# A change to a kernel

A Trainium2 kernel in raw Bass. Each change is traced through the code before it is run; then its result is given, and at the end why.

## The inputs

The reference program's inputs, by name, type and shape:

~~~text
L0_attn_x: float32 [8, 256, 128]
L0_attn_Wz: float32 [128, 128]
L0_attn_bz: float32 [128]
L0_attn_Wza: float32 [128, 128]
L0_attn_bza: float32 [128]
L0_attn_Wy: float32 [128, 128]
L0_attn_by: float32 [128]
L0_attn_Wya: float32 [128, 128]
L0_attn_bya: float32 [128]
L0_attn_norm_w: float32 [128]
L0_attn_lc_re: float32 [128]
L0_attn_lc_im: float32 [128]
L0_ffn_router_w: float32 [8, 128]
L0_ffn_rg: float32 [8, 128, 512]
L0_ffn_ru: float32 [8, 128, 512]
L0_ffn_rd: float32 [8, 512, 128]
L0_ffn_sg: float32 [128, 1024]
L0_ffn_su: float32 [128, 1024]
L0_ffn_sd: float32 [1024, 128]
L1_attn_W_attn: float32 [128, 384]
L1_attn_b_attn: float32 [384]
L1_attn_W_proj: float32 [128, 128]
L1_attn_b_proj: float32 [128]
L1_ffn_w1_w: float32 [512, 128]
L1_ffn_w1_s: float32 [512]
L1_ffn_w2_w: float32 [512, 128]
L1_ffn_w2_s: float32 [512]
L1_ffn_h1_w: float32 [512, 512]
L1_ffn_h1_s: float32 [512]
L1_ffn_h2_w: float32 [512, 512]
L1_ffn_h2_s: float32 [512]
L1_ffn_w3_w: float32 [128, 512]
L1_ffn_w3_s: float32 [128]
L2_attn_w_r: float32 [128, 128]
L2_attn_w_k: float32 [128, 128]
L2_attn_w_v: float32 [128, 128]
L2_attn_w_g: float32 [128, 128]
L2_attn_w_o: float32 [128, 128]
L2_attn_time_maa_k: float32 [128]
L2_attn_time_maa_v: float32 [128]
L2_attn_time_maa_r: float32 [128]
L2_attn_time_maa_g: float32 [128]
L2_attn_time_decay: float32 [16]
L2_attn_time_faaaa: float32 [16]
L2_attn_ln_g: float32 [128]
L2_attn_ln_b: float32 [128]
L2_ffn_wg_red: float32 [16, 128]
L2_ffn_wg: float32 [8, 16]
L2_ffn_w1: float32 [8, 128, 512]
L2_ffn_b1: float32 [8, 512]
L2_ffn_w2: float32 [8, 512, 128]
L2_ffn_b2: float32 [8, 128]
L3_attn_W: float32 [128, 384]
L3_ffn_w_gate: float32 [128, 8]
L3_ffn_w1: float32 [8, 128, 256]
L3_ffn_w3: float32 [8, 128, 256]
L3_ffn_w2: float32 [8, 256, 128]
~~~

## The kernel

This version passes the check below. Parts that the changes do not touch are left out, as marked.

~~~python
import math
from contextlib import ExitStack
import concourse.bass as bass
from concourse import mybir
F32 = mybir.dt.float32
BF16 = mybir.dt.bfloat16
I32 = mybir.dt.int32
U32 = mybir.dt.uint32
ALU = mybir.AluOpType
ACT = mybir.ActivationFunctionType
AX_X = mybir.AxisListType.X
P = 128
B, SEQ = 8, 256
N = B * SEQ
T = 512
NT = N // T
NTOK = N // P
SPT = T // SEQ
E = 8
CAP = int(1.25 * N / E)
H, HD = 16, 8
HID0, SH0 = 512, 1024
# ... lines 23 to 25 left out
EPS_LN = 1e-5
EPS_RMS = 1e-6
EPS_GN = 1e-5 * 64
EPS_GATE = 1e-4
EPS_F32 = 1.1920928955078125e-07
NEG = -1e30
DOWN = 2.0 ** -16
MATS = ["z0", "za0", "y0", "ya0", "q1", "qs1", "k1", "ks1", "v1", "p1",
        "r2", "k2", "v2", "g2", "o2", "q3", "k3", "v3"]
COLS = [("bz", 1), ("bza", 1), ("by", 1), ("bya", 1), ("norm_w", 1), ("lc_re", 1), ("lc_im", 1),
# ... lines 36 to 40 left out
TABS = [("ones_d", P), ("ident", P), ("dec_c", SEQ), ("dec_s", SEQ), ("gro_c", SEQ), ("gro_s", SEQ),
# ... lines 42 to 45 left out
def offsets(items):
    at, out = 0, {}
    for name, n in items:
        out[name] = (at, n)
        at += n
    return out, at
COL_AT, COL_N = offsets(COLS)
TAB_AT, TAB_N = offsets(TABS)
class Steps:
    def __init__(self, sem, names, turns=1, base=0):
        self.sem, self.names, self.base = sem, {n: k + 1 for k, n in enumerate(names)}, base
        self.per = len(names)
        self.end = base + turns * self.per
    def at(self, name, turn=0):
        return turn * self.per + (self.base + self.names[name])
    def turn_end(self, turn=0):
        return turn * self.per + (self.base + self.per)
def build(nc, d):
    ctx = ExitStack()
    with ctx:
        def sb(name, shape, dt=F32):
            return ctx.enter_context(nc.sbuf_tensor(name, shape, dt))
        def sem(name):
            return ctx.enter_context(nc.semaphore(name))
# ... lines 70 to 76 left out
        wb = sb("wb", [P, 5632])
        work = sb("work", [P, 19968])
        rt = work[:, 10240:11520].rearrange("p (a b) -> p a b", b=NTOK * E)
        ps = ctx.enter_context(nc.psum_tensor("ps", [P, 8, T], F32))
        def mat(name):
            k = MATS.index(name)
            return mats[:, k * P:(k + 1) * P]
        def col(name, k=0, rows=P):
            return cols[0:rows, COL_AT[name][0] + k:COL_AT[name][0] + k + 1]
        def colv(name, rows=P):
            a, n = COL_AT[name]
            return cols[0:rows, a:a + n]
        def tab(name, rows=P):
            a, n = TAB_AT[name]
            return tabs[0:rows, a:a + n]
        def tabseq(name):
            return tab(name).rearrange("p (o s) -> p o s", o=1).broadcast_to([P, SPT, SEQ])
        def two(ap):
            return ap.rearrange("p (o s) -> p o s", s=SEQ)
        identb, causalb, upto, onesb = [bft[:, k * P:(k + 1) * P] for k in range(4)]
        ident = tab("ident")
        def tile(ap, i):
            return ap[:, bass.ds(i * T, T)]
        def bank(k):
            return ps[:, k, :] if isinstance(k, int) else ps[:, bass.ds(k, 1), :].rearrange("p o t -> p (o t)")
        ld_x, ld_small, ld_w0, ld_w1, ld_w23, stored = [sem(n) for n in
            ("ld_x", "ld_small", "ld_w0", "ld_w1", "ld_w23", "stored")]
        met = {n: sem(f"met_{n}") for n in ("pe", "act", "dve")}
        passed = {n: [0] for n in met}
        def meet(name, eng):
            passed[name][0] += 1
            eng.drain().then_inc(met[name], 1)
            for other in met:
                if other != name:
                    eng.wait_ge(met[other], passed[name][0])
        s = {}
        started = []
        def steps(key, names, turns=1, after=None):
            if after is None:
                s[key] = Steps(sem(key), names, turns, 1)
                started.append(s[key].sem)
            else:
                s[key] = Steps(s[after].sem, names, turns, s[after].end)
            return s[key]
# ... lines 121 to 131 left out
        def ln_pe(L, eng):
            a, b = s[f"ln{L}_pe1"], s[f"ln{L}_pe2"]
            with eng.Fori(0, NT) as i:
                eng.matmul(bank(i), tab("ones_d"), tile(x, i), start=True, stop=True).then_inc(a.sem, 1)
            with eng.Fori(0, NT) as i:
                q = s[f"ln{L}_act1"]
                eng.wait_ge(q.sem, q.at("sq", i))
                eng.matmul(bank(i + 4), tab("ones_d"), tile(ln_sq, i), start=True, stop=True).then_inc(b.sem, 1)
            meet("pe", eng)
        def ln_dve(L, eng):
            a, b = s[f"ln{L}_dve1"], s[f"ln{L}_dve2"]
            with eng.Fori(0, NT) as i:
                q = s[f"ln{L}_pe1"]
                eng.wait_ge(q.sem, q.at("mean", i))
                eng.tensor_tensor(tile(xn, i), tile(x, i), bank(i), ALU.subtract).then_inc(a.sem, 1)
            with eng.Fori(0, NT) as i:
                q = s[f"ln{L}_act3"]
                eng.wait_ge(q.sem, q.at("rstd", i))
                eng.tensor_tensor(tile(xn, i), tile(xn, i), tile(ln_rs, i), ALU.mult).then_inc(b.sem, 1)
            meet("dve", eng)
# ... lines 152 to 168 left out
        EPSV = [EPS_LN, EPS_RMS, EPS_GN, EPS_F32]
        def eps_ap(v):
            k = EPSV.index(v)
            return epst[:, k:k + 1]
# ... lines 173 to 286 left out
        R = {k: rt[:, n, :].rearrange("p (t e) -> p t e", e=E) for n, k in enumerate(
# ... lines 288 to 291 left out
        Q = {k: rk[:, n, :] for n, k in enumerate(
# ... lines 293 to 300 left out
        XT = {0: 16384, 2: 16640, 3: 16384}
        xtok = {L: work[:, a:a + N] for L, a in XT.items()}
        xsq = work[:, 0:N]
        NTILES = {2: 24, 3: 39}
        assert NTILES[2] >= (N + E * (P - 1)) // P and NTILES[3] >= (2 * N + E * (P - 1)) // P
        SLOTS = {0: E * CAP, 2: (NTILES[2] + 3) * P, 3: (NTILES[3] + 3) * P}
        xg = {L: nc.dram_tensor(f"xg{L}", (SLOTS[L], P), F32, kind="Internal").ap() for L in SLOTS}
        yg = {L: nc.dram_tensor(f"yg{L}", (SLOTS[L] + P if L == 0 else NTILES[L] * P, P), F32, kind="Internal").ap()
# ... lines 309 to 312 left out
        CH = {0: 2, 2: 1, 3: 2}
        GOT = {0: work[:, 14336:18432], 2: wa[:, 0:2048], 3: wa[:, 0:4096]}
        zeros = work[:, 19456:19968]
        ZEROS = {L: -(-SLOTS[L] // T) + (L == 0) for L in SLOTS}
        zeros_made = sem("zeros_made")
        def chunk0(table, c):
            return table[c * T:(c + 1) * T, :].rearrange("(a p) d -> p a d", p=P)
        def chunk0_sb(ap, c):
            return ap[:, c * T:(c + 1) * T].rearrange("p (a d) -> p a d", d=P)
        def bce(ap):
            return ap.rearrange("p (t o) -> p t o", o=1).broadcast_to([P, NTOK, E])
# ... lines 324 to 328 left out
        DVE_R = {
# ... lines 330 to 335 left out
        PE_R = {0: [f"t{g}" for g in range(6)] + ["cnt"], 2: ["nrm", "wc"] + [f"t{g}" for g in range(6)] + ["cnt"],
                3: [f"t{g}" for g in range(6)] + ["cnt"]}
        ACT_R = {0: [f"q{g}" for g in range(NTOK)] + ["log", "rms", "e2"], 2: ["sqw", "root", "e2"], 3: ["e2"]}
# ... lines 339 to 342 left out
        TW = P + E
        wc = sb("wc", [P, E])
        def group(g):
            return range(3 * g, min(3 * g + 3, NTOK))
# ... lines 347 to 387 left out
        def r_dve(L, eng):
            st, pe, ac = s[f"r{L}_dve"], s[f"r{L}_pe"], s[f"r{L}_act"]
            n = [0]
            def did(ins, name):
                ins.then_inc(st.sem, 1)
                n[0] += 1
                assert st.names[name] == n[0], (L, name, n[0])
                eng.wait_ge(st.sem, st.at(name))
# ... lines 396 to 415 left out
            def best(lg, names, m, oh):
                did(eng.tensor_reduce(Q[m], lg, AX_X, ALU.max), names[0])
                did(eng.tensor_tensor(R["eq"], lg, bce(Q[m]), ALU.is_equal), names[1])
                did(eng.tensor_tensor(R["eq"], R["eq"], code, ALU.mult), names[2])
                did(eng.tensor_reduce(Q["cm"], R["eq"], AX_X, ALU.max), names[3])
                did(eng.tensor_tensor(R[oh], R["eq"], bce(Q["cm"]), ALU.is_equal), names[4])
            best(R["lg"], best1, "m1", "oh1")
            if L == 2:
                did(eng.tensor_copy(selb[:, :], flat["oh1"]), "sel")
                did(eng.tensor_tensor(R["eq"], R["lg"], bce(Q["m1"]), ALU.subtract), "lgm")
            else:
                did(eng.scalar_tensor_tensor(out=R["lg2"], in0=R["oh1"], scalar=NEG, in1=R["lg"],
                                             op0=ALU.mult, op1=ALU.add), "lg2")
                best(R["lg2"], best2[1:], "m2", "oh2")
                did(eng.tensor_tensor(selb[:, :], flat["oh1"], flat["oh2"], ALU.add), "sel")
                did(eng.tensor_tensor(Q["d"], Q["m2"], Q["m1"], ALU.subtract), "d")
            eng.wait_ge(pe.sem, pe.at("cnt"))
            e_t = lambda ap: ap.rearrange("p (e t) -> p e t", t=NTOK)
            did(eng.tensor_copy(e_t(flat["tt"]), ps[:, 6, P:2 * P].rearrange("p (t e) -> p e t", e=E)), "tt")
            did(eng.tensor_tensor_scan(inc[:, 0, :], tab("keep_t"), flat["tt"], 0.0, ALU.mult, ALU.add), "inc")
            did(eng.tensor_tensor(inc[:, 1, :], inc[:, 0, :], flat["tt"], ALU.subtract), "exc")
            did(eng.tensor_tensor(R["cum"], ps[:, 6, 0:P].rearrange("p (t e) -> p t e", e=E),
                                  inc[:, 1, :].rearrange("p (e t) -> p t e", t=NTOK), ALU.add), "cum")
            def of_choice(k, what, name, out):
                oh = R[f"oh{k}"]
                did(eng.tensor_tensor(R["t2"], oh, R[what], ALU.mult), name[0])
                did(eng.tensor_reduce(out, R["t2"], AX_X, ALU.add), name[1])
# ... lines 443 to 453 left out
            else:
# ... lines 455 to 461 left out
                did(eng.tensor_tensor_scan(c["end"], one8[:, :], c["nt"], 0.0,
                                           ALU.mult, ALU.add), "end")
                did(eng.tensor_tensor(c["st"], c["end"], c["nt"], ALU.subtract), "st")
                did(eng.tensor_scalar(c["base"], c["st"], float(P), -1.0, ALU.mult, ALU.add), "base")
                ctmp = xn1[0:1, 0:42 * E].rearrange("p (t e) -> p t e", e=E)
# ... lines 467 to 496 left out
        def scatter(L, eng):
            dv = s[f"r{L}_dve"]
            eng.wait_ge(dv.sem, dv.end)
            eng.wait_ge(zeroed[L], 16 * ZEROS[L])
            for k in range(CH[L]):
                for t in range(NTOK):
                    eng.indirect_dma_start(xg[L], bass.IndirectOffsetOnAxis(ap=slots[:, k, t:t + 1], axis=0),
                                           xtok[L][:, t * P:(t + 1) * P], None, bounds_check=SLOTS[L] - 1,
                                           oob_is_err=False).then_inc(scattered[L], 16)
        def gather(L, eng):
            rows = yg[L].shape[0]
            if L == 0:
                eng.wait_ge(yg0_stored, 16 * NCH0)
            else:
                for k in range(3):
                    eng.wait_ge(s[f"x{L}_stored{k}"].sem, 16 * TURNS[L] + 1)
            for k in range(CH[L]):
                for t in range(NTOK):
                    eng.indirect_dma_start(GOT[L][:, k * N + t * P:k * N + (t + 1) * P], None, yg[L],
                                           bass.IndirectOffsetOnAxis(ap=slots[:, k, t:t + 1], axis=0),
                                           bounds_check=rows - 1, oob_is_err=False).then_inc(gathered[L], 16)
        for L in (0, 2, 3):
# ... lines 519 to 521 left out
        def b_act(L, eng):
            st = s[f"b{L}_act"]
            eng.wait_ge(gathered[L], 16 * NTOK * CH[L])
            for t in range(NTOK):
                g = GOT[L][:, t * P:(t + 1) * P]
                eng.activation(g, g, ACT.Copy, scale=Q["w1"][:, t:t + 1]).then_inc(st.sem, 1)
            meet("act", eng)
        def b_dve(L, eng):
# ... lines 530 to 542 left out
        def b_pe(L, eng):
            st, ac, dv = s[f"b{L}_pe"], s[f"b{L}_act"], s[f"b{L}_dve"]
            for t in range(NTOK):
                if CH[L] == 2:
                    eng.wait_ge(dv.sem, dv.at(f"m{t}"))
                else:
                    eng.wait_ge(ac.sem, ac.at(f"a{t}"))
                mm = eng.transpose(ps[:, t // 4, (t % 4) * P:(t % 4 + 1) * P], GOT[L][:, t * P:(t + 1) * P], ident)
                if t % 4 == 3:
                    mm.then_inc(st.sem, 1)
            meet("pe", eng)
        SW0 = 3 * E * HID0
        NS = SH0 // P
# ... lines 556 to 582 left out
        def sf0_act(eng):
            st, pe, dv = s["sf0_act"], s["sf0_pe"], s["sf0_dve"]
            eng.preload_act_table(ACT.Silu)
            with eng.Fori(0, NT) as i:
                for k in range(NS):
                    eng.wait_ge(pe.sem, pe.at(f"g{k}", i))
                    if k >= 2:
                        eng.wait_ge(dv.sem, dv.at(f"h{k - 2}", i))
                    eng.activation(sf_sg[k % 2], bank(k % 2), ACT.Silu).then_inc(st.sem, 1)
            meet("act", eng)
        def sf0_dve(eng):
            st, pe, ac = s["sf0_dve"], s["sf0_pe"], s["sf0_act"]
            with eng.Fori(0, NT) as i:
                for k in range(NS):
                    eng.wait_ge(pe.sem, pe.at(f"u{k}", i))
                    eng.wait_ge(ac.sem, ac.at(f"s{k}", i))
                    if k >= 3:
                        eng.wait_ge(pe.sem, pe.at(f"d{k - 3}", i))
                    eng.tensor_tensor(sf_h[k % 3], sf_sg[k % 2], bank(2 + k % 2), ALU.mult).then_inc(st.sem, 1)
                eng.wait_ge(pe.sem, pe.at(f"d{NS - 1}", i))
                eng.tensor_tensor(tile(x, i), tile(x, i), bank(6), ALU.add).then_inc(st.sem, 1)
            meet("dve", eng)
# ... lines 605 to 629 left out
        def ef0_sync(eng):
            ac = s["ef0_act"]
            eng.wait_ge(scattered[0], 16 * NTOK * CH[0])
            for c in range(NCH0):
                eng.dma_start(chunk0_sb(xin0, c), chunk0(xg[0], c)).then_inc(xg0_loaded, 16)
            for c in range(NCH0):
                eng.wait_ge(ac.sem, ac.at(f"out{c}"))
                eng.dma_start(chunk0(yg[0], c), chunk0_sb(xin0, c)).then_inc(yg0_stored, 16)
        def ef0_pe(eng):
            st, ac, dv = s["ef0_pe"], s["ef0_act"], s["ef0_dve"]
            def turn_tiles(c, src, name):
                for n in range(4):
                    a = c * T + n * P
                    mm = eng.transpose(ps[:, 6 + c % 2, n * P:(n + 1) * P], src[:, a:a + P], ident)
                mm.then_inc(st.sem, 1)
            eng.wait_ge(xg0_loaded, 16 * NCH0)
# ... lines 646 to 674 left out
        def ef0_act(eng):
            st, pe, dv = s["ef0_act"], s["ef0_pe"], s["ef0_dve"]
            for c in range(NCH0):
                eng.wait_ge(pe.sem, pe.at(f"in{c}"))
                eng.activation(xgT[:, c * T:(c + 1) * T], bank(6 + c % 2), ACT.Copy).then_inc(st.sem, 1)
            for k in range(NK0 + 3):
                if k < NK0:
# ... lines 682 to 685 left out
                for c in outs0.get(k, []):
                    eng.wait_ge(pe.sem, pe.at(f"out{c}"))
                    eng.activation(xin0[:, c * T:(c + 1) * T], bank(6 + c % 2), ACT.Copy).then_inc(st.sem, 1)
            meet("act", eng)
        def ef0_dve(eng):
# ... lines 691 to 704 left out
        TURNS = {2: NTILES[2] // 3, 3: NTILES[3] // 3}
        EW = {2: 2 * HID2 + P, 3: 3 * HID3}
        EBASE = {2: 0, 3: E * (2 * HID2 + P)}
        NBX = {2: HID2 // P, 3: HID3 // P}
        slot_mem = [work[:, 6144 + k * 1408:6144 + (k + 1) * 1408] for k in range(3)]
        x_w = [m[:, 0:512] for m in slot_mem]
        x_h = [m[:, 512:1024] for m in slot_mem]
        x_T = [m[:, 1024:1152] for m in slot_mem]
        x_sg = [m[:, 1024 + 128:1408] for m in slot_mem]
        x_in = [work[:, 18688 + k * P:18688 + (k + 1) * P] for k in range(3)]
        x_out = [work[:, 19072 + k * P:19072 + (k + 1) * P] for k in range(3)]
        x_b1 = [work[:, 11400 + k * 4:11404 + k * 4] for k in range(3)]
        T_BANK, Y_BANK = [0, 6, 7], [4, 5, 4]
        XO = ["g0", "g1", "y0", "g2", "y1", "y2"]
        for L in (2, 3):
            steps(f"x{L}_pe", XO, TURNS[L])
            steps(f"x{L}_turned", ["t0", "t1", "t2"], TURNS[L] + 1)
            steps(f"x{L}_act", ["a0", "a1", "a2"] if L == 3 else ["a0", "r1", "k1", "a1", "r2", "k2", "a2", "r3", "k3"],
                  TURNS[L])
            steps(f"x{L}_ready", ["r0", "r1", "r2"], TURNS[L] + 1)
            steps(f"x{L}_dve", ["h0", "h1", "y0", "h2", "y1", "y2"] if L == 3
                  else ["y0", "r1", "k1", "y1", "r2", "k2", "y2"], TURNS[L])
            for k in range(3):
                steps(f"x{L}_loaded{k}", ["l"] * 1)
                steps(f"x{L}_stored{k}", ["l"] * 1)
        assert TURNS[2] == B
        parts2 = wb[:, 4352:5120].bitcast(BF16).rearrange("p (m n t) -> p m n t", m=2, n=3)
        left2 = wb[:, 5120:5376]
        pd2 = {nm: nc.dram_tensor(f"parts2_{nm}", (n, P, N), BF16, kind="Internal").ap()
               for nm, n in (("r", 5), ("k", 3))}
        steps("parts2_out", ["l"])
        def part2(eng, n, m, i):
            seq = bass.ds(i * SEQ, SEQ)
            src = work[:, bass.ds(i * SEQ + 2048 * m, SEQ)] if m or n == 0 else left2
            return eng.activation(parts2[:, m, n, :], src, ACT.Copy)
        def parts2_sync(eng, i):
            ac = s["x2_act"]
            eng.wait_ge(ac.sem, ac.at("k3", i))
            for nm, m, lo, hi in (("r", 0, 0, 3), ("r", 0, 3, 5), ("k", 1, 0, 3)):
                eng.dma_start(pd2[nm][lo:hi, :, bass.ds(i * SEQ, SEQ)].rearrange("n c t -> c n t"),
                              parts2[:, m, 0:hi - lo, :]).then_inc(s["parts2_out"].sem, 16)
        def experts_of(eng, j):
            v = eng.value_load(etab[0:1, bass.ds(j, 1) if not isinstance(j, int) else slice(j, j + 1)],
                               min_val=0, max_val=E ** 3 - 1)
            return [v % E, v // E % E, v // (E * E)]
        def weights_at(L, e):
            return e * EW[L] + EBASE[L]
        def x_sync(L, eng):
            pe, tn, dv = s[f"x{L}_pe"], s[f"x{L}_turned"], s[f"x{L}_dve"]
            ld = [s[f"x{L}_loaded{k}"].sem for k in range(3)]
            sd = [s[f"x{L}_stored{k}"].sem for k in range(3)]
            def load(t, k):
                eng.dma_start(x_in[k], xg[L][bass.ds(t * P, P), :]).then_inc(ld[k], 16)
            def store(t, k):
                eng.dma_start(yg[L][bass.ds(t * P, P), :], x_out[k]).then_inc(sd[k], 16)
            eng.wait_ge(scattered[L], 16 * NTOK * CH[L])
            for k in range(3):
                load(k, k)
            for k in range(3):
                eng.wait_ge(tn.sem, tn.at(f"t{k}"))
                load(3 + k, k)
            with eng.Fori(0, TURNS[L] - 1) as i:
# ... lines 767 to 778 left out
        def x_pe(L, eng):
# ... lines 780 to 782 left out
            def turn(k, j):
                eng.wait_ge(ld[k], j * 16 + 17)
                eng.transpose(ps[:, T_BANK[k], 0:P], x_in[k], ident).then_inc(tn.sem, 1)
            def first(k, i):
                eng.wait_ge(rd.sem, rd.at(f"r{k}", i))
                for n in range(4):
                    mm = eng.matmul(ps[:, 1 + k, n * P:(n + 1) * P], x_w[k][:, n * P:(n + 1) * P], x_T[k],
                                    start=True, stop=True)
                mm.then_inc(st.sem, 1)
            def second(k, i, at):
                q, nm = (ac, f"a{k}") if L == 2 else (dv, f"h{k}")
                eng.wait_ge(ld_w23, 16)
                eng.wait_ge(q.sem, q.at(nm, i))
                eng.wait_ge(dv.sem, dv.at("y0", i) if k == 2 else i * dv.per + dv.base)
                for n in range(nb):
                    mm = eng.matmul(ps[:, Y_BANK[k], 0:P], x_h[k][:, n * P:(n + 1) * P],
                                    wa[:, bass.ds(at + 512 + n * P, P)], start=(n == 0), stop=(n == nb - 1))
                mm.then_inc(st.sem, 1)
            for k in range(3):
# ... lines 802 to 814 left out
        def x_act(L, eng):
            st, pe, dv = s[f"x{L}_act"], s[f"x{L}_pe"], s[f"x{L}_dve"]
            eng.preload_act_table(ACT.Gelu if L == 2 else ACT.Silu)
            with eng.Fori(0, TURNS[L]) as i:
                for k in range(3):
# ... lines 820 to 827 left out
                    if L == 2:
                        if k == 0:
                            po = s["parts2_out"]
                            eng.wait_ge(po.sem, i * 48 + 1)
                        else:
                            eng.wait_ge(dv.sem, dv.at(f"k{k}", i))
                        for m in range(2):
                            part2(eng, k, m, i).then_inc(st.sem, 1)
            meet("act", eng)
        def x_dve(L, eng):
            st, pe, ac, tn, rd = [s[f"x{L}_{n}"] for n in ("dve", "pe", "act", "turned", "ready")]
            sd = [s[f"x{L}_stored{k}"].sem for k in range(3)]
            def fetch(k, j, e, last=None):
                eng.wait_ge(tn.sem, tn.at(f"t{k}", j))
                eng.tensor_copy(x_w[k], wa[:, bass.ds(weights_at(L, e), 512)])
                if L == 2:
                    b = COL_AT["b1_2"][0]
                    if last is not None:
                        eng.wait_ge(ac.sem, ac.at(f"a{k}", last))
                    eng.tensor_copy(x_b1[k], cols[:, bass.ds(e * 4 + b, 4)])
                eng.tensor_copy(x_T[k], ps[:, T_BANK[k], 0:P]).then_inc(rd.sem, 1)
            def less_part(n, i):
                eng.wait_ge(ac.sem, ac.at(f"k{n + 1}", i))
                r_, k_ = [work[:, bass.ds(i * SEQ + 2048 * m, SEQ)] for m in range(2)]
                eng.tensor_tensor(left2, r_ if n == 0 else left2, parts2[:, 0, n, :], ALU.subtract)\
                   .then_inc(st.sem, 1)
                eng.tensor_tensor(k_, k_, parts2[:, 1, n, :], ALU.subtract).then_inc(st.sem, 1)
            def hidden(k, i):
                eng.wait_ge(ac.sem, ac.at(f"a{k}", i))
                eng.tensor_tensor(x_h[k][:, 0:2 * P], x_sg[k], ps[:, 1 + k, 2 * P:4 * P], ALU.mult)\
                   .then_inc(st.sem, 1)
            def result(k, i, e):
                eng.wait_ge(sd[k], i * 16 + 1)
                eng.wait_ge(pe.sem, pe.at(f"y{k}", i))
                if L == 2:
                    eng.tensor_tensor(x_out[k], ps[:, Y_BANK[k], 0:P], wa[:, bass.ds(weights_at(L, e) + 2 * HID2, P)], ALU.add)\
                       .then_inc(st.sem, 1)
                else:
                    eng.tensor_copy(x_out[k], ps[:, Y_BANK[k], 0:P]).then_inc(st.sem, 1)
            eng.wait_ge(ld_w23, 16)
            for k, e in enumerate(experts_of(eng, 0)):
                fetch(k, 0, e)
            with eng.Fori(0, TURNS[L]) as i:
                here = experts_of(eng, i) if L == 2 else [None] * 3
                ahead = experts_of(eng, i + 1)
                if L == 3:
                    hidden(0, i)
                    hidden(1, i)
# ... lines 876 to 888 left out
        VP = 16 * 136
        q1, k1, v1 = [work[:, k * N:(k + 1) * N] for k in range(3)]
        y1 = q1
        PR = 9 * HD
# ... lines 893 to 911 left out
        pd1 = {nm: nc.dram_tensor(f"parts1_{nm}", (n, HD, H, N), BF16, kind="Internal").ap()
# ... lines 913 to 938 left out
        def p1_act(eng):
            st, dv = s["p1_act"], s["p1_dve"]
            with eng.Fori(0, NT) as i:
                for n, src in enumerate(("", "r", "s")):
                    for m, t in (("q", q1), ("k", k1)):
                        eng.wait_ge(dv.sem, dv.at(m + src, i))
                        eng.activation(tile(parts1[m][n], i), tile(t, i), ACT.Copy).then_inc(st.sem, 1)
            meet("act", eng)
        def p1_dve(eng):
# ... lines 948 to 960 left out
            with eng.Fori(0, NT) as i:
# ... lines 962 to 964 left out
                for n in (1, 2):
                    for m, t in (("q", q1), ("k", k1)):
                        eng.wait_ge(ac.sem, ac.at(f"{m}{n}", i))
                        eng.tensor_tensor(tile(t, i), tile(t, i), tile(parts1[m][n - 1], i), ALU.subtract)\
                           .then_inc(st.sem, 1)
            sv, pv = s["p1_dve_v"], s["p1_pe_v"]
# ... lines 971 to 974 left out
        def c1_sync(eng):
            ac, pe = s["p1_act"], s["c1_pe"]
            def out(m, n, at, i):
                eng.dma_start(pd1[m][at].rearrange("d h t -> h d t")[:, :, i * T:(i + 1) * T],
                              parts1[m][n][:, i * T:(i + 1) * T]).then_inc(parts_out, 16)
            def pack(b, a):
                for r in range(3):
                    rows = slice(r * 3 * HD, (r + 1) * 3 * HD)
                    eng.dma_start(qpk[a][rows], pd1["q"][r:r + 3, :, :, bass.ds(b * SEQ, SEQ)]
                                  .rearrange("j d h t -> (j d) h t")).then_inc(s[packed1[a]].sem, 16)
                    eng.dma_start(kpk[a][rows], pd1["k"][0:3, :, :, bass.ds(b * SEQ, SEQ)]
                                  .rearrange("j d h t -> (j d) h t")).then_inc(s[packed1[a]].sem, 16)
            for i in range(NT):
# ... lines 988 to 1002 left out
        def dve_names(a):
            out = [f"{a}v0", f"{a}v1"]
            out += [f"{a}mx{n}" for n in range(3)]
            for u in range(4):
                for h in range(4 * u, 4 * u + 4):
                    out += [f"{a}c{h}"]
                    if u < 3 and h % 4 != 1:
                        out += [f"{a}mx{3 * (u + 1) + (0, None, 1, 2)[h % 4]}"]
            return out + [f"{a}den"]
        def pe_names1(a):
            out = [f"{a}S{n}" for n in range(3)]
            for h in range(H):
                if h < 12 and h % 4 != 1:
                    out += [f"{a}S{3 * (h // 4 + 1) + (0, None, 1, 2)[h % 4]}"]
                out += [f"{a}T{h}"]
                if h:
                    out += [f"{a}Y{h - 1}"]
            return out + [f"{a}Y{H - 1}"]
        def act_names1(a):
            out = []
            for u in range(4):
                out += [f"{a}e0_{h}" for h in range(4 * u, 4 * u + 4)] + [f"{a}e1_{h}" for h in range(4 * u, 4 * u + 4)]
            return out + [f"{a}y"]
# ... lines 1026 to 1060 left out
                    def tr(h):
                        u = h // 4
                        eng.wait_ge(ac.sem, ac.at(f"{a}e1_{h}", i))
                        if h >= 2:
                            eng.wait_ge(dv.sem, dv.at(f"{a}c{h - 2}", i))
                        pp0 = p0[u % 2][:, (h % 4) * P:(h % 4 + 1) * P]
                        pp1 = p1[u % 2][:, (h % 4) * SEQ:(h % 4 + 1) * SEQ]
                        bk = ps[:, 4 + h % 2, :]
                        eng.transpose(bk[:, 0:P], pp0, ident)
                        eng.transpose(bk[:, P:2 * P], pp1[:, 0:P], ident)
                        eng.transpose(bk[:, 2 * P:3 * P], pp1[:, P:SEQ], ident).then_inc(st.sem, 1)
                    def pv(h):
                        eng.wait_ge(dv.sem, dv.at(f"{a}c{h}", i))
                        if h == 0 and a == 0:
                            eng.wait_ge(ac.sem, i * ac.per + ac.base)
                        yy = ps[:, 6 + a, 0:SEQ]
                        eng.matmul(yy, vpad[a][0][:, h * P:(h + 1) * P], pT[h % 3][:, 0:SEQ],
                                   start=(h == 0), stop=False, skip_group_check=True)
                        eng.matmul(yy[:, P:SEQ], vpad[a][1][:, h * P:(h + 1) * P], pT[h % 3][:, SEQ:SEQ + P],
                                   start=False, stop=(h == H - 1), skip_group_check=True).then_inc(st.sem, 1)
# ... lines 1081 to 1090 left out
        def c1_act(eng):
            st, pe, dv = s["c1_act"], s["c1_pe"], s["c1_dve"]
            eng.preload_act_table(ACT.Exp)
            with eng.Fori(0, B // 2) as i:
                for a in range(2):
# ... lines 1096 to 1114 left out
                    eng.wait_ge(pe.sem, pe.at(f"{a}Y{H - 1}", i))
                    eng.activation(y1[:, bass.ds((i * 2 + a) * SEQ, SEQ)], ps[:, 6 + a, 0:SEQ], ACT.Copy)\
                       .then_inc(st.sem, 1)
            meet("act", eng)
        def c1_dve(eng):
            st, pe, ac = s["c1_dve"], s["c1_pe"], s["c1_act"]
            eng.wait_ge(v_zeroed, 4)
            with eng.Fori(0, B // 2) as i:
                for a in range(2):
                    b = i * 2 + a
                    for c in range(2):
                        eng.tensor_copy(vpad[a][c].rearrange("p (h c) -> p h c", c=136)[:, :, 0:HD],
                                        v1[:, bass.ds(b * SEQ + c * P, P)].rearrange("p (h c) -> p h c", c=HD))\
                           .then_inc(st.sem, 1)
                    def mx(n):
                        u, w = n // 3, n % 3
                        eng.wait_ge(pe.sem, pe.at(f"{a}S{n}", i))
                        if w == 0:
                            eng.tensor_reduce(nmx[:, 32 * a + 4 * u:32 * a + 4 * u + 4],
                                              ps[:, n % 4, :].rearrange("p (h k) -> p h k", h=4), AX_X, ALU.max,
                                              negate=True).then_inc(st.sem, 1)
                        else:
                            h0 = 32 * a + 16 + 4 * u + 2 * (w - 1)
                            eng.tensor_reduce(nmx[:, h0:h0 + 2], ps[:, n % 4, :].rearrange("p (h k) -> p h k", h=2),
                                              AX_X, ALU.max, negate=True).then_inc(st.sem, 1)
# ... lines 1140 to 1148 left out
                    eng.wait_ge(ac.sem, ac.at(f"{a}e1_{H - 1}", i))
                    eng.tensor_copy(den_all[:, bass.ds(b * 32, 32)], den1[:, 32 * a:32 * a + 32])\
                       .then_inc(st.sem, 1)
            meet("dve", eng)
# ... lines 1153 to 1198 left out
        for nm, n in (("w1", 512), ("w2", 512), ("h1", 2048), ("h2", 2048), ("w3", 512)):
            tern[nm] = wb[:, at:at + n]
            at += n
        sgl = [work[:, 16384 + k * T:16384 + (k + 1) * T] for k in range(2)]
# ... lines 1203 to 1211 left out
        def g1_pe(eng):
            st, dv = s["g1_pe_a"], s["g1_dve_a"]
            eng.wait_ge(ld_w1, 16)
            with eng.Fori(0, NT) as i:
                for j in range(4):
# ... lines 1217 to 1222 left out
                    eng.matmul(bank(2 + j % 2), tern["w2"][:, j * P:(j + 1) * P], tile(xn, i), start=True, stop=True)\
                       .then_inc(st.sem, 1)
            for nm, src, key, akey in (("h1", ha, "g1_pe_b", "g1_act_b"), ("h2", hb, "g1_pe_c", "g1_act_c")):
                st, ac = s[key], s[akey]
                with eng.Fori(0, NT) as i:
# ... lines 1228 to 1232 left out
                    for o in range(4):
                        eng.wait_ge(ac.sem, i * ac.per + (ac.base - ac.per + o + 1))
                        for k in range(4):
                            mm = eng.matmul(bank(4 + o), tern[nm][:, k * 512 + o * P:k * 512 + (o + 1) * P],
                                            tile(src[k], i), start=(k == 0), stop=(k == 3))
                        mm.then_inc(st.sem, 1)
            st, ac, dv = s["g1_pe_d"], s["g1_act_c"], s["g1_dve_d"]
# ... lines 1240 to 1285 left out
        aT = [work[:, 16896 + k * 512:16896 + (k + 1) * 512] for k in range(3)]
        kw = wb[:, 0:1024]
        s0 = wb[:, 1024:2048]
        wkt = wb[:, 2048:2064]
        wbt = wb[:, 2064:2192]
        lam = wb[:, 2192:2192 + 16]
        lamc = wb[:, 2208:2209]
        expo = wb[:, 2216:2232]
        g2 = wb[:, 2304:4352]
        steps("t2_act0", ["lam", "lamc", "wk", "wb"] + [f"d{h}" for h in range(H)])
        steps("t2_dve0", ["lamm", "lamcm", "ex"] + [f"m{h}" for h in range(H)] + [f"u{h}" for h in range(H)]
              )
# ... lines 1298 to 1308 left out
        def t2_act(eng):
            st, dv = s["t2_act0"], s["t2_dve0"]
            eng.activation(lam, colv("td_bc"), ACT.Exp).then_inc(st.sem, 1)
            eng.activation(lamc, col("td_ch"), ACT.Exp).then_inc(st.sem, 1)
            eng.wait_ge(dv.sem, dv.at("ex"))
            eng.activation(wkt, expo, ACT.Exp).then_inc(st.sem, 1)
            eng.activation(wbt, tab("iota_q"), ACT.Exp, scale=lamc).then_inc(st.sem, 1)
            for h in range(H):
                eng.activation(decay[:, h * P:(h + 1) * P], tab("lag"), ACT.Exp, scale=lam[:, h:h + 1])\
                   .then_inc(st.sem, 1)
# ... lines 1319 to 1328 left out
                eng.tensor_tensor(dh, dh, tab("before"), ALU.mult).then_inc(st.sem, 1)
# ... lines 1330 to 1366 left out
        def p2_act(eng):
            eng.preload_act_table(ACT.Silu)
            st, pe = s["p2_act"], s["p2_pe"]
            dv = s["p2_dve"]
            eng.wait_ge(dv.sem, dv.at("xg"))
            with eng.Fori(0, NT) as i:
                eng.wait_ge(pe.sem, pe.at("g", i))
                eng.activation(tile(g2, i), bank(2), ACT.Silu).then_inc(st.sem, 1)
            meet("act", eng)
        def p2_dve(eng):
            st = s["p2_dve"]
            x3 = xn[:, :].rearrange("p (b t) -> p b t", t=SEQ)
            d3 = xxs.rearrange("p (b t) -> p b t", t=SEQ)
            eng.tensor_tensor(d3[:, :, 1:SEQ], x3[:, :, 0:SEQ - 1], x3[:, :, 1:SEQ], ALU.subtract)\
               .then_inc(st.sem, 1)
            eng.tensor_scalar(d3[:, :, 0:1], x3[:, :, 0:1], -1.0, None, ALU.mult).then_inc(st.sem, 1)
# ... lines 1383 to 1407 left out
                                         in0=bank(2 + n).rearrange("p (b c) -> p b c", c=P), scalar=float(HD),
                                         in1=same, op0=ALU.mult, op1=ALU.mult).then_inc(d3s.sem, 1)
            meet("dve", eng)
        steps("c2_dve0", ["z0", "z1"])
        steps("c2_dve", [f"{a}{n}" for a in range(2) for n in
              ["v0"] + [f"a{n}" for n in range(4)] + ["v1"] + [f"a{n}" for n in range(4, 8)]], B // 2, "c2_dve0")
        steps("c2_act", ["0y", "1y"], B // 2)
        steps("c2_pe", [f"{a}{n}" for a in range(2) for n in [f"S{n}" for n in range(3)] + [x_ for n in range(8)
              for x_ in ([f"S{n + 3}"] if n + 3 < 8 else []) + [f"Y{n}"]]], B // 2)
        for a in range(2):
            steps(f"c2_packed{a}", ["l"])
        def c2_sync(eng):
            pe = s["c2_pe"]
            def pack(b, a):
                for r in range(3):
                    rows = slice(r * 3 * HD, (r + 1) * 3 * HD)
                    for m, src in enumerate((pd2["r"][r:r + 3], pd2["k"][0:3])):
                        eng.dma_start(pk2[a][rows, m], src[:, :, bass.ds(b * SEQ, SEQ)]
                                      .rearrange("j (d h) t -> (j d) h t", h=H)).then_inc(s[f"c2_packed{a}"].sem, 16)
            for n in met:
                eng.wait_ge(met[n], PHASES.index("x2") + 2)
            eng.wait_ge(s["parts2_out"].sem, 48 * B + 1)
            pack(0, 0)
            pack(1, 1)
            with eng.Fori(0, B // 2 - 1) as i:
                for a in range(2):
                    eng.wait_ge(pe.sem, pe.at(f"{a}S7", i))
                    pack(i * 2 + 2 + a, a)
        def c2_pe(eng):
            st, dv, ac = s["c2_pe"], s["c2_dve"], s["c2_act"]
            with eng.Fori(0, B // 2) as i:
                def S(a, n):
                    c, u = n // 4, n % 4
                    if n == 0:
                        eng.wait_ge(s[f"c2_packed{a}"].sem, i * 96 + 97)
                    if n >= 4:
                        eng.wait_ge(dv.sem, dv.at(f"{a}a{n - 4}", i))
                    elif a == 1:
                        eng.wait_ge(dv.sem, dv.at(f"0a{n + 4}", i))
                    else:
                        eng.wait_ge(dv.sem, i * dv.per + dv.base)
                    for h in range(4 * u, 4 * u + 4):
                        mm = eng.matmul(ps[:, n % 4, (h % 4) * P:(h % 4 + 1) * P],
# ... lines 1451 to 1453 left out
                def Y(a, n):
                    c, u = n // 4, n % 4
                    if n == 0:
                        eng.wait_ge(ac.sem, i * ac.per + ac.base)
                    eng.wait_ge(dv.sem, dv.at(f"{a}a{n}", i))
                    for h in range(4 * u, 4 * u + 4):
                        mm = eng.matmul(ps[:, 4 + a, c * P:(c + 1) * P], vp2[c][:, h * P:(h + 1) * P],
                                        aT[n % 3][:, (h % 4) * P:(h % 4 + 1) * P],
                                        start=(h == 0), stop=(h == H - 1), skip_group_check=True)
                    mm.then_inc(st.sem, 1)
                for a in range(2):
                    for n in range(3):
                        S(a, n)
                    for n in range(8):
                        if n + 3 < 8:
                            S(a, n + 3)
                        Y(a, n)
            meet("pe", eng)
        def c2_act(eng):
            st, pe = s["c2_act"], s["c2_pe"]
            with eng.Fori(0, B // 2) as i:
                for a in range(2):
                    eng.wait_ge(pe.sem, pe.at(f"{a}Y7", i))
                    eng.activation(y2q[:, bass.ds((i * 2 + a) * SEQ, SEQ)], ps[:, 4 + a, 0:SEQ], ACT.Copy)\
                       .then_inc(st.sem, 1)
            meet("act", eng)
        def c2_dve(eng):
            z, st, pe = s["c2_dve0"], s["c2_dve"], s["c2_pe"]
            for c in range(2):
                eng.memset(vp2[c], 0.0).then_inc(z.sem, 1)
            eng.wait_ge(z.sem, z.end)
            with eng.Fori(0, B // 2) as i:
                for a in range(2):
                    for n in range(8):
                        c, u = n // 4, n % 4
                        if u == 0:
                            if a:
                                eng.wait_ge(pe.sem, pe.at(f"0Y{n + 3}", i))
                            else:
                                eng.wait_ge(pe.sem, i * pe.per + pe.base)
                            eng.tensor_copy(vp2[c][:, 0:H * 129].rearrange("p (h c) -> p h c", c=129)[:, :, 0:P:H],
                                            v2[:, bass.ds((i * 2 + a) * SEQ + c * P, P)]
                                            .rearrange("p (c h) -> p h c", h=H)).then_inc(st.sem, 1)
                        eng.wait_ge(pe.sem, pe.at(f"{a}S{n}", i))
                        if n >= 3:
                            eng.wait_ge(pe.sem, pe.at(f"{a}Y{n - 3}", i))
                        elif a:
                            eng.wait_ge(pe.sem, pe.at(f"0Y{[6, 7, 7][n]}", i))
                        eng.tensor_tensor(aT[n % 3], ps[:, n % 4, :], decay[:, u * 4 * P:(u + 1) * 4 * P], ALU.mult)\
                           .then_inc(st.sem, 1)
            meet("dve", eng)
# ... lines 1505 to 1556 left out
        def o2_dve(eng):
# ... lines 1558 to 1568 left out
            with eng.Fori(0, NT) as i:
                q = s["o2_pe1"]
                eng.wait_ge(q.sem, q.at("mean", i))
                eng.tensor_tensor(tile(gn["c"], i), tile(y2q, i), bank(i), ALU.subtract)\
                   .then_inc(s["o2_dve1"].sem, 1)
            st = s["o2_dve2"]
# ... lines 1575 to 1595 left out
        def p3_pe(eng):
            st, dv = s["p3_pe"], s["p3_dve"]
            with eng.Fori(0, NT) as i:
                eng.wait_ge(dv.sem, i * dv.per + dv.base)
                eng.matmul(bank(0), mat("q3"), tile(xn, i), start=True, stop=True).then_inc(st.sem, 1)
                eng.matmul(bank(1), mat("k3"), tile(xn, i), start=True, stop=True).then_inc(st.sem, 1)
            for t in range(NTOK):
                mm = eng.matmul(ps[:, 4 + t // 4, (t % 4) * P:(t % 4 + 1) * P], xn[:, t * P:(t + 1) * P], mat("v3"),
                                start=True, stop=True)
                if t % 4 == 3:
                    mm.then_inc(s["p3_pe_v"].sem, 1)
            meet("pe", eng)
        def p3_dve(eng):
            st, pe = s["p3_dve"], s["p3_pe"]
            with eng.Fori(0, NT) as i:
                for nm, dst, k in (("q", q3, 0), ("k", k3, 1)):
                    eng.wait_ge(pe.sem, pe.at(nm, i))
                    eng.tensor_copy(tile(dst, i), bank(k)).then_inc(st.sem, 1)
            for i in range(NT):
                q = s["p3_pe_v"]
                eng.wait_ge(q.sem, q.at("v", i))
                eng.tensor_copy(v3[:, i * T:(i + 1) * T], bank(4 + i)).then_inc(s["p3_dve_v"].sem, 1)
            meet("dve", eng)
# ... lines 1619 to 1623 left out
            def prev(e):
                return f"c3{half - 1}_{e}" if half else None
# ... lines 1626 to 1630 left out
        def c3_pe(half, eng):
            st, dv, ac = s[f"c3{half}_pe"], s[f"c3{half}_dve"], s[f"c3{half}_act"]
            with eng.Fori(0, B // 4) as i:
                for a in range(2):
# ... lines 1635 to 1637 left out
                    for c in range(2):
                        mm = eng.matmul(ps[:, a, c * SEQ:(c + 1) * SEQ], kst3[a][:, c * P:(c + 1) * P],
                                        q3[:, bass.ds(b * SEQ, SEQ)], start=True, stop=True)
                    mm.then_inc(st.sem, 1)
                    eng.wait_ge(dv.sem, dv.at(f"{a}v1", i))
# ... lines 1643 to 1647 left out
        def c3_act(half, eng):
            st, dv, pe = s[f"c3{half}_act"], s[f"c3{half}_dve"], s[f"c3{half}_pe"]
            eng.preload_act_table(ACT.Exp)
            with eng.Fori(0, B // 4) as i:
                for a in range(2):
                    eng.wait_ge(pe.sem, i * pe.per + pe.base)
                    eng.activation(kst3[a], k3[:, bass.ds((i * 2 + a + half * (B // 2)) * SEQ, SEQ)], ACT.Copy).then_inc(st.sem, 1)
                    eng.wait_ge(dv.sem, dv.at(f"{a}nb", i))
                    for c in range(2):
# ... lines 1657 to 1660 left out
        def c3_dve(half, eng):
            st, pe, ac = s[f"c3{half}_dve"], s[f"c3{half}_pe"], s[f"c3{half}_act"]
            with eng.Fori(0, B // 4) as i:
                for a in range(2):
# ... lines 1665 to 1673 left out
                    for c in range(2):
                        eng.tensor_scalar(vs3[a][:, c * P:(c + 1) * P], v3[:, bass.ds(b * SEQ + c * P, P)],
                                          sm3[a][:, 6 + c:7 + c], None, ALU.mult).then_inc(st.sem, 1)
                    eng.wait_ge(pe.sem, pe.at(f"{a}o", i))
                    xt = x[:, bass.ds(b * SEQ, SEQ)]
                    eng.tensor_tensor(xt, xt, ps[:, 2 + a, 0:SEQ], ALU.add).then_inc(st.sem, 1)
            meet("dve", eng)
        PHASES = ["ln0", "r0", "sf0", "ef0", "a0", "b0", "ln1", "p1", "c1", "o1", "g1", "ln2", "r2", "p2", "x2", "c2", "o2", "b2",
                  "ln3", "r3", "p3", "c3 first half", "x3", "c3 second half", "b3"]
        WA_FREE = PHASES.index("o1") + 2
        ALL = len(PHASES) + 1
        set_up = sem("set_up")
        def clear(L, eng):
            for a in range(0, SLOTS[L], T):
                n = min(T, SLOTS[L] - a)
                eng.dma_start(xg[L][a:a + n, :].rearrange("(a p) d -> p a d", p=P),
                              zeros[:, 0:n].rearrange("p (a d) -> p a d", d=P)).then_inc(zeroed[L], 16)
        block = ctx.enter_context(nc.Block())
        @block.sync
        def _(eng):
# ... lines 1694 to 1701 left out
            eng.dma_start(wa[:, :], d["w0"]).then_inc(ld_w0, 16)
            eng.dma_start(wb[:, :], d["w1"]).then_inc(ld_w1, 16)
            clear(2, eng)
            clear(3, eng)
            ef0_sync(eng)
            c1_sync(eng)
            for n in met:
                eng.wait_ge(met[n], WA_FREE)
            eng.dma_start(wa[:, :], d["w23"]).then_inc(ld_w23, 16)
            x_sync(2, eng)
            c2_sync(eng)
            x_sync(3, eng)
            for n in met:
                eng.wait_ge(met[n], ALL)
            eng.dma_start(d["out"], x[:, :]).then_inc(stored, 16)
            eng.wait_ge(stored, 16)
        @block.gpsimd
        def _(eng):
            eng.memset(zeros[:, :], 0.0).then_inc(zeros_made, 1)
            for q in started:
                eng.sem_inc(q, 1)
            for k, v in enumerate(EPSV):
                eng.memset(epst[:, k:k + 1], v * DOWN)
            eng.memset(ones16[:, :], 1.0)
            eng.memset(one8[:, :], 1.0)
            eng.memset(epst[:, 4:5], 0.5 * math.log(DOWN)).then_inc(set_up, 1)
            scatter(0, eng)
            gather(0, eng)
            for n in met:
                eng.wait_ge(met[n], PHASES.index("b0") + 2)
            for k in range(2):
                for c in range(2):
                    eng.memset(vpad[k][c], 0.0).then_inc(v_zeroed, 1)
            for L in (2, 3):
                scatter(L, eng)
                gather(L, eng)
        @block.tensor
        def _(eng):
            eng.wait_ge(set_up, 1)
            eng.wait_ge(ld_x, 32)
            meet("pe", eng)
            ln_pe(0, eng)
            eng.wait_ge(ld_small, 48)
# ... lines 1745 to 1832 left out
def tables():
# ... lines 1834 to 1853 left out
    for n in ("cosq", "sinq", "cosk", "sink"):
        t[n + "_row"] = np.tile(t[n].T, (P, 1))
    t["hmask"] = (p[:, None] // HD == np.arange(H)[None, :])
    t["code"] = np.tile(E - np.arange(E), (P, 1))
# ... lines 1858 to 1860 left out
    t["iota_q"] = np.tile(p, (P, 1))
# ... lines 1862 to 1864 left out
    t["keep_t"] = np.tile(np.arange(P) % NTOK != 0, (P, 1))
    t["first_slot"] = np.tile(np.arange(E) * CAP - 1, (P, 1))
    t["starts"] = np.tile(P * np.arange(NTOK), (P, 1))
    t["tiles"] = np.tile(np.arange(42), (P, 1))
    t["places"] = np.tile([1, E, E * E], (P, 14))
# ... lines 1870 to 1872 left out
def kernel(**inputs):
# ... lines 1874 to 1884 left out
    by = _np.arange(P).reshape(H, HD).T.reshape(-1)
# ... lines 1886 to 1890 left out
    def rows(v, n):
        return _np.tile(v[None, :], (P, 1)) if n is None else v.reshape(n, P).T
    def below(v):
        return cat([v, _np.zeros((P - v.shape[0], v.shape[1]), v.dtype)], axis=0)
    c = {"bz": rows(a["L0_attn_bz"], 1), "bza": rows(a["L0_attn_bza"], 1), "by": rows(a["L0_attn_by"], 1),
# ... lines 1896 to 1903 left out
         "td_ch": rows(_np.tile(a["L2_attn_time_decay"], HD), 1), "ln_g": rows(a["L2_attn_ln_g"][by], 1),
# ... lines 1905 to 1909 left out
    def up(w):
        return w.transpose(1, 0, 2).reshape(P, -1)
    def down(w):
        return w.reshape(-1, P, w.shape[-1]).transpose(1, 0, 2).reshape(P, -1)
# ... lines 1914 to 1926 left out
    d = {k: nc.dram_tensor(f"in_{k}", v.shape, _mybir.dt.from_np(v.dtype), kind="ExternalInput").ap()
         for k, v in arrays.items()}
    d["out"] = nc.dram_tensor("out", (P, N), F32, kind="ExternalOutput").ap()
# ... lines 1930 to 1933 left out
~~~

## The check

Each version is built for the chip and then run in the instruction-level simulator with its race detector on. The run must end, and the outputs must be finite and agree with the reference within bounds. A version can fail by a data race, a semaphore race, a deadlock, NaN or inf, wrong values, a read of memory that it has not written, or a refusal by the build. The simulator fills memory that was never written with NaN and refuses most reads of bytes that still belong to an earlier tile.

## Change 1, to the kernel above

~~~diff
--- before.py
+++ after.py
@@ -728,21 +728,23 @@
                 steps(f"x{L}_loaded{k}", ["l"] * 1)
                 steps(f"x{L}_stored{k}", ["l"] * 1)
         assert TURNS[2] == B
-        parts2 = wb[:, 4352:5120].bitcast(BF16).rearrange("p (m n t) -> p m n t", m=2, n=3)
-        left2 = wb[:, 5120:5376]
+        parts2_mem = work[:, 11500:13036].bitcast(BF16)
+        def parts2(m, lo, hi, i):
+            return parts2_mem[:, bass.ds(i % 2 * (6 * SEQ) + (3 * m + lo) * SEQ, (hi - lo) * SEQ)]
+        left2 = work[:, 18432:18688]
         pd2 = {nm: nc.dram_tensor(f"parts2_{nm}", (n, P, N), BF16, kind="Internal").ap()
                for nm, n in (("r", 5), ("k", 3))}
         steps("parts2_out", ["l"])
         def part2(eng, n, m, i):
             seq = bass.ds(i * SEQ, SEQ)
             src = work[:, bass.ds(i * SEQ + 2048 * m, SEQ)] if m or n == 0 else left2
-            return eng.activation(parts2[:, m, n, :], src, ACT.Copy)
+            return eng.activation(parts2(m, n, n + 1, i), src, ACT.Copy)
         def parts2_sync(eng, i):
             ac = s["x2_act"]
             eng.wait_ge(ac.sem, ac.at("k3", i))
             for nm, m, lo, hi in (("r", 0, 0, 3), ("r", 0, 3, 5), ("k", 1, 0, 3)):
                 eng.dma_start(pd2[nm][lo:hi, :, bass.ds(i * SEQ, SEQ)].rearrange("n c t -> c n t"),
-                              parts2[:, m, 0:hi - lo, :]).then_inc(s["parts2_out"].sem, 16)
+                              parts2(m, 0, hi - lo, i).rearrange("p (n t) -> p n t", t=SEQ)).then_inc(s["parts2_out"].sem, 16)
         def experts_of(eng, j):
             v = eng.value_load(etab[0:1, bass.ds(j, 1) if not isinstance(j, int) else slice(j, j + 1)],
                                min_val=0, max_val=E ** 3 - 1)
@@ -849,9 +851,9 @@
             def less_part(n, i):
                 eng.wait_ge(ac.sem, ac.at(f"k{n + 1}", i))
                 r_, k_ = [work[:, bass.ds(i * SEQ + 2048 * m, SEQ)] for m in range(2)]
-                eng.tensor_tensor(left2, r_ if n == 0 else left2, parts2[:, 0, n, :], ALU.subtract)\
+                eng.tensor_tensor(left2, r_ if n == 0 else left2, parts2(0, n, n + 1, i), ALU.subtract)\
                    .then_inc(st.sem, 1)
-                eng.tensor_tensor(k_, k_, parts2[:, 1, n, :], ALU.subtract).then_inc(st.sem, 1)
+                eng.tensor_tensor(k_, k_, parts2(1, n, n + 1, i), ALU.subtract).then_inc(st.sem, 1)
             def hidden(k, i):
                 eng.wait_ge(ac.sem, ac.at(f"a{k}", i))
                 eng.tensor_tensor(x_h[k][:, 0:2 * P], x_sg[k], ps[:, 1 + k, 2 * P:4 * P], ALU.mult)\
@@ -1426,7 +1428,7 @@
                                       .rearrange("j (d h) t -> (j d) h t", h=H)).then_inc(s[f"c2_packed{a}"].sem, 16)
             for n in met:
                 eng.wait_ge(met[n], PHASES.index("x2") + 2)
-            eng.wait_ge(s["parts2_out"].sem, 48 * B + 1)
+            eng.wait_ge(s["parts2_out"].sem, 48 * B + 49)
             pack(0, 0)
             pack(1, 1)
             with eng.Fori(0, B // 2 - 1) as i:
@@ -1479,6 +1481,7 @@
             meet("act", eng)
         def c2_dve(eng):
             z, st, pe = s["c2_dve0"], s["c2_dve"], s["c2_pe"]
+            eng.wait_ge(s["parts2_out"].sem, 48 * B + 49)
             for c in range(2):
                 eng.memset(vp2[c], 0.0).then_inc(z.sem, 1)
             eng.wait_ge(z.sem, z.end)
@@ -1720,6 +1723,7 @@
             eng.memset(zeros[:, :], 0.0).then_inc(zeros_made, 1)
             for q in started:
                 eng.sem_inc(q, 1)
+            eng.sem_inc(s["parts2_out"].sem, 48)
             for k, v in enumerate(EPSV):
                 eng.memset(epst[:, k:k + 1], v * DOWN)
             eng.memset(ones16[:, :], 1.0)
~~~

### Trace

1. Hunks in order.
 - Hunk 1: `parts2` leaves `wb` columns 4352..5120 for `work[:, 11500:13036]`, viewed as bf16, with two halves chosen by `i % 2`. `left2` goes from `wb[:, 5120:5376]` to `work[:, 18432:18688]`. `part2` and `parts2_sync` use the new accessor.
 - Hunk 2: `less_part` reads through the accessor.
 - Hunk 3: the `c2_sync` wait on `parts2_out` rises from 48 * B + 1 to 48 * B + 49.
 - Hunk 4: `c2_dve` gains the same wait before the `vp2` memsets.
 - Hunk 5: gpsimd adds 48 to `parts2_out` at the start.
 - Unchanged: in `x_act`, `eng.wait_ge(po.sem, i * 48 + 1)`.

2. Sizes. 13036 - 11500 = 1536 fp32 columns, which is 3072 bf16. One turn needs 2 * 3 * 256 = 1536 bf16, so two halves need 3072. The highest slice is i odd, m = 1, n = 2: offset 1536 + 5 * 256 = 2816, length 256, end 3072. It fits exactly. Element alignment holds. The DMA views are [128, 3, 256] and [128, 2, 256], matching `rearrange("n c t -> c n t")` on the DRAM side, and dim 0 alone carries partitions.

3. Does the new range meet live bytes of x2? `slot_mem` ends at 6144 + 3 * 1408 = 10368. `x_b1` spans 11400..11412. `x_in` begins at 18688. `rt` is `work[:, 10240:11520]`, so columns 11500..11520 belong to its last row. The router wrote it in r2, and DVE, ACT and PE meet between r2 and x2. Later use of the routing goes through `Q["w1"]`, in `rk`, through `slots` and through `etab`. The same row already receives `x_b1` in x2. The homes of `decay`, `vp2`, `pk2` and `v2` are in left-out lines, so an overlap with those cannot be settled here.

4. Does `left2` collide with the scatter of L = 2? `xtok[2]` is 16640..18688, so it contains `left2`, and gpsimd's indirect DMAs read it. `x_sync` holds `eng.wait_ge(scattered[L], 16 * NTOK * CH[L])` before `load(0, 0)`. PE's `turn` waits for `ld[k]`, `fetch` waits for `tn`, PE's `first` waits for `rd`, and ACT's a0 needs PE's result (its printed body is partly left out). `fetch` itself runs on DVE ahead of any `less_part`. DVE's first write to `left2` therefore follows the whole scatter, by `eng.wait_ge(tn.sem, tn.at(f"t{k}", j))`. Closed. `aT` ends at 16896 + 1536 = 18432, exactly where `left2` begins.

5. DVE and ACT within a turn. ACT writes part n, DVE subtracts after `ac.at(f"k{n + 1}", i)`, and ACT's next part waits for `dv.at(f"k{k}", i)`. Turn i + 1's first write of `left2` waits for k1 of turn i + 1, which follows ACT's r3 read of turn i in ACT's strict FIFO with completion counts. Turn i's reuse of a half follows DVE's reads of turn i - 2 by the k2 wait in that turn. These hazards close.

6. The initial count. `steps("parts2_out", ["l"])` puts the semaphore in `started`, so it gets 1, then 48 more: 49. Both increments precede `set_up` on gpsimd, long before x2. After B = 8 turns the total is 49 + 8 * 48 = 433 = 48 * B + 49. The waits in `c2_sync` and `c2_dve` ask for exactly the total, so all 24 DMAs must have landed. Those two are sound.

7. The wait in `x_act`, by hand.
 - i = 0: needs 1, value 49, passes at once and writes half 0.
 - i = 1: needs 49, passes at once and writes half 1, while turn 0's DMAs may still read half 0. This is the purpose of the two halves.
 - i = 2: needs 97 = 49 + 48, and then overwrites half 0. The intended meaning is that turn 0's three DMAs are done.
 - i = 7: needs 337 = 49 + 6 * 48, intended to mean turns 0..5 are done.

8. Can another turn's increments supply those 48? `parts2_sync` waits only for `ac.at("k3", i)` and then issues three DMAs, all with `.then_inc(s["parts2_out"].sem, 16)`. ACT reaches k3 of turn 1 with no need of turn 0's DMAs, since the i = 1 wait is already met. So turn 0's and turn 1's six DMAs can be in flight together, all on one semaphore. A value of 97 can come from, for instance, most of the engine increments of turn 0's DMAs and some of turn 1's, with the third of turn 0 still reading half 0.

9. Could issue on one queue order them? The Trainium skill's page "DMA: Bandwidth & Descriptors" states that completion is not FIFO per issuing engine, and that two in-flight DMAs sharing a semaphore can let a wait for the earlier pass on the later one's engine increments; it asks for one semaphore per in-flight slot. Queue order does not close this.

10. Does another printed wait separate the turns? The stores, `stored{k}` and `loaded{k}` are separate semaphores and concern `x_in` and `x_out`. Before its wait for 97, the turn-2 path on ACT through `pe`, `dv` and `ac` does not observe completion of a parts DMA. The loop body of `x_sync` is partly left out; its setup names `pe`, `tn`, `dv`, `ld` and `sd`, with no `parts2_out`. The old code was safe because i * 48 + 1 was the full total issued so far: turn i - 1 had to land entirely before ACT wrote. The extra 48 removes exactly that. By contrast, `loaded{k}`, `stored{k}` and `c2_packed{a}` each have their own semaphore per slot.

11. The consequence is double: the wait at i >= 2 can be met by different increments, and ACT's write of `parts2(m, 0, 1, i)` is then unordered with a DMA read of the same half. The ambiguity lies in the wait itself, which precedes that write.

12. The rest. The `c2_dve` wait sits ahead of `eng.memset(vp2[c], 0.0)` on the same engine, and the c2 packing also waits for the total. `bass.ds(i % 2 * ...)` uses modulo on a loop value, as `experts_of` does on a loaded value. Neither shows a fault.

13. Weighing. The sizes, `left2`, the c2 waits and the initial count hold. The shared `parts2_out` with two turns in flight does not, from turn 2 on. A checker that tracks which increments may meet a wait stops there as a semaphore race; the data race on the half is the second candidate, met just after. A pass would require DMA completions on one queue to be taken as ordered, or a wait in the left-out loop lines. The forecast is a semaphore race.

Verdict before the run: it fails with a semaphore race (chance of passing: 15 in 100).

### Result

The version failed with a semaphore race.

~~~text
SemaphoreRace: Activation (I-8061) waits for semaphore $173 parts2_out >= 97, which can be met by SP (I-343) (incremented it to 65), SP (I-348) (incremented it to 81), SP (I-355) (incremented it to 97) and also by SP (I-348) (incremented it to 81), SP (I-355) (incremented it to 97), SP (I-343) (incremented it to 113): on hardware the wait may pass after either.
~~~

## Trying a fix

Step 8 found this fault. The wait for 97 is turn 2's `i * 48 + 1`; turn 0 supplies 65, 81 and 97, but SP (I-343)'s increment, also listed at 113, can trail a turn-1 increment. Holding turn 1's issue until 97 keeps both halves.

~~~diff
--- before.py
+++ after.py
@@ -743,4 +743,5 @@
             ac = s["x2_act"]
             eng.wait_ge(ac.sem, ac.at("k3", i))
+            eng.wait_ge(s["parts2_out"].sem, i * 48 + 49)
             for nm, m, lo, hi in (("r", 0, 0, 3), ("r", 0, 3, 5), ("k", 1, 0, 3)):
                 eng.dma_start(pd2[nm][lo:hi, :, bass.ds(i * SEQ, SEQ)].rearrange("n c t -> c n t"),
~~~

Before turn i issues, 49 + 48 * i is the whole count so far. Turn i - 1's increments therefore follow those that the activation's `i * 48 + 1` counts, so they cannot stand in for them. The sync wait needs only DMAs already issued, so no deadlock arises, and the total stays 433. The remaining risk is an overlap of `work[:, 11500:13036]` with live bytes whose homes are left out, which the first fault may have hidden. Chance of passing: 80 in 100.

The patched version passed the check.

The run confirms that the issue wait clears the race in the simulator (not run on a chip). It cures the fault: ACT still fills one half while DMAs read the other, but DMAs of two turns no longer overlap. The try reads "SP (I-343)'s increment, also listed at 113" as turn 0's late one; 113 is 97 + 16, most likely the loop's next pass, turn 1. No other printed place needs mending.

## Why change 1 failed

An increment that a wait did not count is safe when it is ordered after the wait, or after the increments that the wait counted; here turn 1's were ordered after neither. The Trainium skill's "DMA: Bandwidth & Descriptors" gives the hardware reason. Before the change ACT waited for every DMA issued so far. A chip could be harmed: ACT may overwrite a half still being read, and wrong parts reach `pd2`. Not run.

The trace in hindsight. The forecast was right. Step 8 decided it, with step 7's values and the page named in step 9. The data race that step 13 put second does not show in the patched version, where 97 implies that all of turn 0 landed. The pass also settles, for the simulator, step 3's open doubt about `work[:, 11500:13036]` and buffers in left-out lines, and the modulo in step 12. Step 10 leaned on left-out lines of `x_sync`; the message bears it out.

To carry over. When a wait on a semaphore shared by several DMAs asks for fewer increments than may have been issued, as when a source goes from one buffer to two, check that each increment it does not count is ordered after the wait or after the increments that it counts.
